# A change to a kernel

A Trainium2 kernel in Tile. Each change is traced through the code before it is run; then its result is given, and at the end why.

## The kernel

This version passes the check below.

~~~python
from contextlib import ExitStack
import math
import concourse.bass as bass
import concourse.tile as tile
from concourse import mybir
from concourse.masks import make_identity
from concourse._compat import with_exitstack
F32 = mybir.dt.float32
F32R = mybir.dt.float32r
I32 = mybir.dt.int32
BF16 = mybir.dt.bfloat16
AF = mybir.ActivationFunctionType
ALU = mybir.AluOpType
P = 128
def group_tiles(n_nodes, n_free, nodes):
    q = nodes / n_nodes
    return math.ceil((nodes + n_free * q + 5.0 * math.sqrt(n_free * q * (1.0 - q)) + 1.0) / P)
@with_exitstack
def gnn_layer(ctx, tc, x, edges, w_self, w_rel, w_ffn1, w_ffn2, rows_in, bf1_in, out, n_edges):
    nc = tc.nc
    N, D = out.shape
    R = w_rel.shape[0]
    F = w_ffn1.shape[1]
    NT = -(-n_edges // P)
    NB = -(-N // P)
    NP = NB * P
    OFF = NP - N
    KD = D // P
    KF = F // P
    EPS = 1e-5
    GN = 30
    NG = -(-N // GN)
    GK = R * GN
    tiles = [group_tiles(N, n_edges - N, min(GN, N - g * GN)) for g in range(NG)]
    GT = tiles[0]
    t0 = [sum(tiles[:g]) for g in range(NG + 1)]
    T = t0[-1]
    FAR = 4096.0
    PE, DVE, ACT, SP = (mybir.EngineType.PE, mybir.EngineType.DVE, mybir.EngineType.Activation,
                        mybir.EngineType.SP)
    const = ctx.enter_context(tc.tile_pool(name="const", bufs=1))
    work = ctx.enter_context(tc.tile_pool(name="work", bufs=2))
    edge = ctx.enter_context(tc.tile_pool(name="edge", bufs=3))
    dram = ctx.enter_context(tc.tile_pool(name="dram", bufs=1, space=bass.MemoryType.DRAM))
    ps = ctx.enter_context(tc.tile_pool(name="ps", bufs=4, space=bass.MemoryType.PSUM))
    ps_acc = ctx.enter_context(tc.tile_pool(name="ps_acc", bufs=2, space=bass.MemoryType.PSUM))
    ps_agg = ctx.enter_context(tc.tile_pool(name="ps_agg", bufs=1, space=bass.MemoryType.PSUM))
    ps_one = ctx.enter_context(tc.tile_pool(name="ps_one", bufs=1, space=bass.MemoryType.PSUM))
    early_stack = ctx.enter_context(ExitStack())
    early = early_stack.enter_context(tc.tile_pool(name="early", bufs=1))
    xs = const.tile([P, NB, D], F32, name="xs")
    ed = const.tile([P, NT, 4], I32, name="ed")
    eg = const.tile([P, NG * GT, 4], I32, name="eg")
    wr_sb = const.tile([P, R, KD, D], F32, name="wr_sb")
    brel = const.tile([R + 1, D], F32, name="brel")
    rows = const.tile([P, 5 * D], F32, name="rows")
    ws_sb = early.tile([P, KD, D], F32, name="ws_sb")
    bf1 = const.tile([P, KF], F32, name="bf1")
    w1_sb = const.tile([P, KD, F], F32, name="w1_sb")
    def load_x(b0, b1):
        nc.sync.dma_start(xs[:, b0:b1, :], x[b0 * P:b1 * P, :].rearrange("(b p) d -> p b d", p=P))
    def load_rows(to, n0, n1):
        nc.sync.dma_start(to, bass.AP(tensor=rows_in.tensor, offset=rows_in.offset + n0,
                                      ap=[[0, P], [1, n1 - n0]]))
    def load_group(g, e0):
        nc.sync.dma_start(
            eg[:, t0[g]:t0[g + 1], :].rearrange("p t c -> p (t c)"),
            edges[bass.ds(e0, tiles[g] * P), :].rearrange("(p t) c -> p (t c)", p=P))
    load_x(0, 1)
    load_x(1, 3)
    load_x(3, NB)
    nc.sync.dma_start(ed, edges[0:NT * P, :].rearrange("(p t) c -> p t c", p=P))
    load_group(0, 0)
    nc.sync.dma_start(ws_sb, w_self.rearrange("(k p) n -> p k n", p=P))
    nc.sync.dma_start(brel, rows_in[:, 0:(R + 1) * D].rearrange("o (r d) -> (o r) d", r=R + 1))
    nc.sync.dma_start(bf1, bf1_in)
    def later_loads():
        load_rows(rows, (R + 1) * D, (R + 6) * D)
        nc.sync.dma_start(w1_sb, w_ffn1.rearrange("(k p) f -> p k f", p=P))
    g1_bc, b1_bc, g2_bc, b2_bc, bf2_bc = (rows[:, i * D:(i + 1) * D] for i in range(5))
    ident = const.tile([P, P], F32, name="ident")
    make_identity(nc, ident)
    ones = const.tile([P, 1], F32, name="ones")
    nc.vector.memset(ones, 1.0)
    half = const.tile([P, 1], F32, name="half")
    nc.vector.memset(half, -0.5)
    rs_col = const.tile([P, 1], F32, name="rs_col")
    nc.vector.memset(rs_col, -8192.0)
    key_row = const.tile([P, P], F32, name="key_row")
    nc.gpsimd.iota(key_row, pattern=[[1, P]], base=0, channel_multiplier=0,
                   allow_small_or_imprecise_dtypes=True)
    base_row = const.tile([P, NG * GT], F32, name="base_row")
    nc.gpsimd.iota(base_row, pattern=[[GN, NG], [0, GT]], base=0, channel_multiplier=0,
                   allow_small_or_imprecise_dtypes=True)
    def variance(in_, name):
        st = work.tile([P, 6], F32, tag="bn", name=f"st_{name}")
        nc.vector.bn_stats(st, in_)
        mv = work.tile([P, 2], F32, tag="mv", name=f"mv_{name}", bufs=6)
        nc.vector.bn_aggr(mv, st)
        t = work.tile([P, 3], F32, tag="rs", name=f"rs_{name}", bufs=6)
        nc.vector.tensor_scalar(t[:, 0:1], mv[:, 1:2], EPS, None, op0=ALU.add)
        return mv[:, 0:1], t
    RS = -8192.0
    def rsqrt_scaled(t):
        v, y, a = (t[:, j:j + 1] for j in range(3))
        nc.vector.tensor_scalar(y.bitcast(I32), v.bitcast(I32), 1, None, op0=ALU.logical_shift_right)
        nc.vector.tensor_scalar(y.bitcast(I32), y.bitcast(I32), -1.0, float(0x5F3759DF),
                                op0=ALU.mult, op1=ALU.add)
        for three in (3.0, 12.0, 768.0):
            nc.vector.scalar_tensor_tensor(a, y, v, y, op0=ALU.mult, op1=ALU.mult)
            nc.vector.scalar_tensor_tensor(y, a, three, y, op0=ALU.subtract, op1=ALU.mult)
        return y
    def rsqrt_pow(t, scale):
        v, y = t[:, 0:1], t[:, 1:2]
        nc.gpsimd.tensor_tensor(y, v, half, op=ALU.pow)
        if scale:
            nc.gpsimd.tensor_tensor(y, y, rs_col, op=ALU.mult)
        return y
    def transposed(dest, in_, name):
        p = ps.tile([P, KD, P], F32, tag="ps", name=f"tp_{name}")
        for k in range(KD):
            nc.tensor.transpose(p[:, k, :], in_[:, k * P:(k + 1) * P], ident)
        nc.scalar.copy(dest, p)
    def store_block(to, i, rows_):
        if i > 0:
            nc.sync.dma_start(to[i * P - OFF:(i + 1) * P - OFF, :], rows_)
            return
        whole = (P - OFF) // 16 * 16
        nc.sync.dma_start(to[0:whole, :], rows_[OFF:OFF + whole])
        nc.sync.dma_start(to[whole:P - OFF, :], rows_[OFF + whole:])
    z = const.tile([P, NB, D], F32, name="z")
    hT = early.tile([P, KD, NP], F32, name="hT")
    h_dram = dram.tile([N, D], F32, name="h_dram")
    z_kept = dram.tile([NP, D], F32, name="z_kept")
    def pre_norm(i, mean, t):
        rstd = rsqrt_pow(t, False)
        nb_ = work.tile([P, 1], F32, tag="nb", name=f"nb_{i}", bufs=4)
        nc.vector.tensor_scalar(nb_, mean, rstd, -1.0, op0=ALU.mult, op1=ALU.mult)
        nc.scalar.activation(z[:, i, :], xs[:, i, :], AF.Relu, bias=nb_, scale=rstd)
        store_block(h_dram, i, z[:, i, :])
    def self_part(i):
        p = ps.tile([P, D], F32, tag="ps", name=f"pz_{i}")
        for k in range(KD):
            nc.tensor.matmul(p, hT[:, k, i * P:(i + 1) * P], ws_sb[:, k, :],
                             start=(k == 0), stop=(k == KD - 1))
        nc.vector.tensor_add(z[:, i, :], p, z[:, i, :])
        nc.sync.dma_start(z_kept[i * P:(i + 1) * P, :], z[:, i, :])
    begin = const.tile([1, NG], I32, name="begin")
    def count_below():
        dst = early.tile([P, NT], F32, name="dst")
        nc.vector.tensor_copy(dst, ed[:, :, 1])
        lt = early.tile([P, NG, NT], BF16, name="lt")
        limits = base_row.rearrange("p (g t) -> p g t", t=GT)[:, :, 0:1]
        nc.vector.tensor_tensor(lt, dst.unsqueeze(1).to_broadcast([P, NG, NT]),
                                limits.to_broadcast([P, NG, NT]), op=ALU.is_lt)
        cnt = early.tile([P, NG], F32, name="cnt")
        nc.vector.reduce_sum(cnt, lt, axis=mybir.AxisListType.X)
        return cnt
    def begins(cnt):
        p = ps.tile([P, D], F32, tag="ps", name="pbegin")
        nc.tensor.matmul(p[0:1, :NG], ones, cnt, start=True, stop=True)
        nc.vector.tensor_copy(begin, p[0:1, :NG])
    def load_groups():
        for g in range(1, NG):
            load_group(g, nc.sync.value_load(begin[0:1, g:g + 1], min_val=0, max_val=n_edges))
            if g % 3 == 2 and 0 < g // 3 <= R:
                r = g // 3 - 1
                nc.sync.dma_start(wr_sb[:, r], w_rel[r].rearrange("(k p) n -> p k n", p=P))
    fl = const.tile([P, 2, NG * GT], F32, name="fl")
    key = const.tile([P, NG * GT], F32, name="key")
    bad = const.tile([P, NG * GT], F32, name="bad")
    wgt = eg[:, :, 3].bitcast(F32)
    def edge_columns(ga, gb):
        s = slice(t0[ga], t0[gb])
        d0, typ = fl[:, 0, s], fl[:, 1, s]
        nc.vector.tensor_copy(fl[:, :, s], eg[:, s, 1:3].rearrange("p t c -> p c t"))
        nc.vector.tensor_sub(d0, d0, base_row[:, s])
        nc.vector.tensor_scalar(bad[:, s], d0, 0.0, None, op0=ALU.is_lt)
        nc.vector.scalar_tensor_tensor(bad[:, s], d0, GN - 0.5, bad[:, s], op0=ALU.is_gt, op1=ALU.add)
        nc.vector.scalar_tensor_tensor(key[:, s], typ, float(GN), d0, op0=ALU.mult, op1=ALU.add)
        nc.vector.scalar_tensor_tensor(key[:, s], bad[:, s], FAR, key[:, s], op0=ALU.mult, op1=ALU.add)
    n_out = const.tile([1, 1], I32, name="n_out")
    def count_outside():
        cnt = const.tile([P, 1], F32, name="n_bad")
        nc.vector.reduce_sum(cnt, bad[:, :T], axis=mybir.AxisListType.X)
        p = ps.tile([P, D], F32, tag="ps", name="pcnt")
        nc.tensor.matmul(p[0:1, 0:1], ones, cnt, start=True, stop=True)
        nc.vector.tensor_scalar(n_out, p[0:1, 0:1], -float(T * P - n_edges), None, op0=ALU.add)
    Q = R + 2
    rdeg = const.tile([P, NB], F32, name="rdeg")
    wsT = const.tile([R + 1, NP], F32, name="wsT")
    NS = (NG + 1) * GN
    sums_dram = dram.tile([Q, NS], F32, name="sums_dram")
    def weight_hots(ga, gb):
        a, b = t0[ga], t0[gb]
        n = b - a
        d0, typ, w = fl[:, 0, a:b], fl[:, 1, a:b], wgt[:, a:b]
        oc = early.tile([P, n, GN], BF16, tag="oc", name=f"oc_{ga}", bufs=2)
        nc.vector.tensor_tensor(oc, d0.unsqueeze(2).to_broadcast([P, n, GN]),
                                key_row[:, :GN].unsqueeze(1).to_broadcast([P, n, GN]), op=ALU.is_equal)
        w3 = early.tile([P, n, 3], BF16, tag="w3", name=f"w3_{ga}")
        rest = early.tile([P, n], F32, tag="rest", name=f"rest_{ga}")
        nc.vector.tensor_copy(w3[:, :, 0], w)
        nc.vector.tensor_sub(rest, w, w3[:, :, 0])
        nc.vector.tensor_copy(w3[:, :, 1], rest)
        nc.vector.tensor_sub(w3[:, :, 2], rest, w3[:, :, 1])
        th = early.tile([P, n, R], BF16, tag="th", name=f"th_{ga}")
        nc.vector.tensor_tensor(th, typ.unsqueeze(2).to_broadcast([P, n, R]),
                                key_row[:, :R].unsqueeze(1).to_broadcast([P, n, R]), op=ALU.is_equal)
        wt = early.tile([P, n, 3, R], BF16, tag="wt", name=f"wt_{ga}", bufs=2)
        nc.vector.tensor_tensor(wt, w3.unsqueeze(3).to_broadcast([P, n, 3, R]),
                                th.unsqueeze(2).to_broadcast([P, n, 3, R]), op=ALU.mult)
        return ga, gb, oc, wt
    def weight_sums(pw, ga, gb, oc, wt):
        for g in range(ga, gb):
            for t in range(t0[g], t0[g + 1]):
                nc.tensor.matmul(pw[:GN, g * 3 * R:(g + 1) * 3 * R], oc[:, t - t0[ga], :],
                                 wt[:, t - t0[ga]].rearrange("p q r -> p (q r)"),
                                 start=(t == t0[g]), stop=(t == t0[g + 1] - 1))
    def weight_end(pw):
        w3 = early.tile([GN, NG, 3, R], F32, name="w3_all")
        nc.vector.tensor_copy(w3, pw[:GN, :NG * 3 * R].rearrange("c (g q r) -> c g q r", q=3, r=R))
        dg = early.tile([GN, Q, NG + 1], F32, name="dg")
        nc.vector.memset(dg, 0.0)
        ws, deg = dg[:, 0:R, 1:], dg[:, R, 1:]
        nc.vector.tensor_add(w3[:, :, 1, :], w3[:, :, 1, :], w3[:, :, 2, :])
        nc.vector.tensor_add(ws, w3[:, :, 0, :].rearrange("c g r -> c r g"),
                             w3[:, :, 1, :].rearrange("c g r -> c r g"))
        nc.vector.reduce_sum(deg, ws.rearrange("c r g -> c g r"), axis=mybir.AxisListType.X)
        nc.vector.tensor_scalar(dg[:, R, :], dg[:, R, :], 1.0, None, op0=ALU.max)
        nc.vector.reciprocal(dg[:, R + 1, :], dg[:, R, :])
        nc.sync.dma_start(sums_dram.rearrange("q (g c) -> c q g", c=GN), dg)
        nc.sync.dma_start(wsT, sums_dram[0:R + 1, GN - OFF:GN - OFF + NP])
        nc.sync.dma_start(rdeg, sums_dram[R + 1, GN - OFF:GN - OFF + NP].rearrange("(b p) -> p b", p=P))
    def bias_part(b, wsT_b):
        p = ps.tile([P, D], F32, tag="ps", name=f"pb_{b}")
        nc.tensor.matmul(p, wsT_b, brel, start=True, stop=True)
        nc.vector.scalar_tensor_tensor(z[:, b, :], p, rdeg[:, b:b + 1], z[:, b, :], op0=ALU.mult, op1=ALU.add)
    def first_norm(b, agg, pool_pow=False):
        zi = z[:, b, :]
        nc.vector.scalar_tensor_tensor(zi, agg, rdeg[:, b:b + 1], zi, op0=ALU.mult, op1=ALU.add)
        mean, t = variance(zi, f"z{b}")
        a = work.tile([P, D], F32, tag="hn", name=f"za_{b}")
        nc.vector.scalar_tensor_tensor(a, zi, mean, g1_bc, op0=ALU.subtract, op1=ALU.mult)
        rstd = rsqrt_pow(t, True) if pool_pow else rsqrt_scaled(t)
        x1 = work.tile([P, D], F32, tag="x1", name=f"x1_{b}")
        nc.vector.scalar_tensor_tensor(x1, a, rstd, b1_bc, op0=ALU.mult, op1=ALU.add)
        nc.vector.tensor_add(zi, x1, bf2_bc)
        return x1
    def feed_forward(i, x1T, w2_sb, late, pool_pow=False):
        gT = late.tile([P, KF, P], F32, tag="gT", name=f"gT_{i}")
        po = []
        def up(f):
            pu = ps.tile([P, D], F32, tag="ps", name=f"pu_{i}_{f}")
            for k in range(KD):
                nc.tensor.matmul(pu[:, :P], w1_sb[:, k, f * P:(f + 1) * P], x1T[:, k, :],
                                 start=(k == 0), stop=(k == KD - 1))
            nc.scalar.activation(gT[:, f, :], pu[:, :P], AF.Gelu, bias=bf1[:, f:f + 1])
        def down(f):
            if f == 0:
                po.append(ps.tile([P, D], F32, tag="ps", name=f"po_{i}"))
            for f_ in (f, f + 1):
                nc.tensor.matmul(po[0], gT[:, f_, :], w2_sb[:, f_, :],
                                 start=(f_ == 0), stop=(f_ == KF - 1))
            if f + 2 < KF:
                return
            y = late.tile([P, D], F32, tag="y", name=f"y_{i}", bufs=2)
            nc.vector.tensor_add(y, po[0], z[:, i, :])
            mean, t = variance(y, f"y{i}")
            a = work.tile([P, D], F32, tag="hn", name=f"ya_{i}")
            nc.vector.scalar_tensor_tensor(a, y, mean, g2_bc, op0=ALU.subtract, op1=ALU.mult)
            rstd = rsqrt_pow(t, True) if pool_pow else rsqrt_scaled(t)
            o = late.tile([P, D], F32, tag="o", name=f"o_{i}", bufs=2)
            nc.vector.scalar_tensor_tensor(o, a, rstd, xs[:, i, :], op0=ALU.mult, op1=ALU.add)
            store_block(out, i, o)
        return ([lambda f=f: up(f) for f in range(KF)] + [lambda f=f: down(f) for f in range(0, KF, 2)])
    yT, acc, ohs, agg = {}, {}, {}, {}
    G = (GT + 1) // 2
    MS = 12
    DIRECT = 36
    def group_of(n):
        return (n - OFF) // GN
    def yT_of(b):
        if b not in yT:
            yT[b] = edge.tile([P, KD, R, P], F32, tag="yT", name=f"yT_{b}", bufs=2)
            if b == 0:
                nc.gpsimd.memset(yT[b][:, :, :, :OFF], 0.0)
        return yT[b]
    def edge_tile(g, t):
        at = t - t0[g]
        ms = edge.tile([P, D], F32, tag="ms", name=f"ms_{t}", bufs=MS)
        nc.gpsimd.indirect_dma_start(out=ms, out_offset=None, in_=h_dram[:, :],
                                     in_offset=bass.IndirectOffsetOnAxis(ap=eg[:, t, 0:1], axis=0))
        w = wgt[:, t:t + 1]
        whole = t < DIRECT and t % 2 == 1
        hi = edge.tile([P, D], F32 if whole else F32R, tag="hi", name=f"hi_{t}")
        nc.scalar.activation(hi, ms, AF.Copy, scale=w)
        parts = [hi]
        if not whole:
            lo = edge.tile([P, D], F32R, tag="lo", name=f"lo_{t}")
            nc.vector.scalar_tensor_tensor(lo, ms, w, hi.bitcast(F32), op0=ALU.mult, op1=ALU.subtract)
            parts.append(lo)
        if at % G == 0:
            n = min(G, tiles[g] - at)
            ohs[g] = edge.tile([P, G, GK], F32R, tag="oh", name=f"oh_{t}", bufs=4)
            nc.vector.tensor_tensor(ohs[g][:, :n, :], key[:, t:t + n].unsqueeze(2).to_broadcast([P, n, GK]),
                                    key_row[:, :GK].unsqueeze(1).to_broadcast([P, n, GK]), op=ALU.is_equal)
        if at == 0:
            acc[g] = ps_acc.tile([P, D], F32, tag="acc", name=f"acc{g}")
        oh = ohs[g][:, at % G, :]
        for part in parts:
            nc.tensor.matmul(acc[g][:GK, :], oh.bitcast(F32) if whole else oh, part,
                             start=(at == 0 and part is hi), stop=(at == tiles[g] - 1 and part is parts[-1]))
        if at == tiles[g] - 1:
            y = edge.tile([P, D], F32, tag="ysum", name=f"ysum_{g}", bufs=2)
            nc.scalar.copy(y[:GK], acc[g][:GK, :])
            return y
    def turn(g, y):
        p = ps.tile([P, KD, GK], F32, tag="ps", name=f"py_{g}")
        for k in range(KD):
            nc.tensor.transpose(p[:, k, :], y[:GK, k * P:(k + 1) * P], ident[:GK, :GK])
        p4 = p.rearrange("p k (r c) -> p k r c", r=R)
        n0 = OFF + g * GN
        n1 = min(n0 + GN, NP)
        for b in range(n0 // P, (n1 - 1) // P + 1):
            a0, a1 = max(n0, b * P), min(n1, (b + 1) * P)
            nc.scalar.copy(yT_of(b)[:, :, :, a0 - b * P:a1 - b * P], p4[:, :, :, a0 - n0:a1 - n0])
    def through_w(b, i):
        if i == 0:
            agg[b] = ps_agg.tile([P, D], F32, tag="agg", name=f"agg{b}")
        for q in (2 * i, 2 * i + 1):
            nc.tensor.matmul(agg[b], yT[b][:, q % KD, q // KD, :], wr_sb[:, q // KD, q % KD, :],
                             start=(q == 0), stop=(q == R * KD - 1))
    late = w2_sb = None
    pw = ps_one.tile([P, D], F32, tag="one", name="pw")
    def begin_late():
        nonlocal late, w2_sb
        early_stack.close()
        late = ctx.enter_context(tc.tile_pool(name="late", bufs=1))
        w2_sb = late.tile([P, KF, D], F32, name="w2_sb")
        nc.sync.dma_start(w2_sb, w_ffn2.rearrange("(k p) n -> p k n", p=P))
    with tc.manual_schedule(engines={PE, DVE, ACT, SP}):
        stats = variance(xs[:, 0, :], "x0")
        for i in range(NB):
            pre_norm(i, *stats)
            if i + 1 < NB:
                stats = variance(xs[:, i + 1, :], f"x{i + 1}")
            if i > 0:
                transposed(hT[:, :, (i - 1) * P:i * P], z[:, i - 1, :], f"h{i - 1}")
        transposed(hT[:, :, (NB - 1) * P:], z[:, NB - 1, :], f"h{NB - 1}")
        edge_columns(0, 1)
        cnt = count_below()
    now = 10.0
    waiting = []
    entered = 0
    def at(ready, rank, cost, step):
        nonlocal entered
        waiting.append((ready, rank, entered, cost, step))
        entered += 1
    def run_until(t):
        nonlocal now
        while waiting:
            ripe = [v for v in waiting if v[0] <= now]
            if now >= t and t < 1e8:
                return
            if not ripe:
                now = min(t, min(v[0] for v in waiting))
                if now >= t:
                    return
                continue
            v = min(ripe, key=lambda v: v[1:3])
            waiting.remove(v)
            now += v[3]
            v[4]()
    def chain(ready, rank, steps):
        (cost, after, step), rest = steps[0], steps[1:]
        def go():
            step()
            if rest:
                chain(now + after, rank, rest)
        at(ready, rank, cost, go)
    def block_steps(b):
        box = {}
        last = b == NB - 1
        def norm():
            box["x1"] = first_norm(b, agg[b], pool_pow=last)
        def turn_x1():
            x1T = late.tile([P, KD, P], F32, tag="x1T", name=f"x1T_{b}", bufs=2)
            transposed(x1T, box["x1"], f"x1_{b}")
            nc.vector.tensor_add(xs[:, b, :], xs[:, b, :], b2_bc)
            box["ff"] = feed_forward(b, x1T, w2_sb, late, pool_pow=last)
        return ([(1.75, 0.0, lambda i=i: through_w(b, i)) for i in range(R * KD // 2)]
                + [(0.0, 12.0 if not last else 7.0, norm), (0.7, 1.5, turn_x1)]
                + [(0.9, 0.0 if s < KF - 1 else 1.0, lambda s=s: box["ff"][s]()) for s in range(KF)]
                + [(1.75, 0.0, lambda s=s: box["ff"][KF + s]()) for s in range(KF // 2)])
    with tc.manual_schedule(engines={PE, SP}):
        cut = [0, 5, 10, 15, NG]
        hots = []
        columns = 1
        def columns_until(g):
            nonlocal columns
            while columns <= g:
                to = min(NG, 2 * columns + 1)
                edge_columns(columns, to)
                columns = to
        def hot(i):
            columns_until(cut[i + 1] - 1)
            hots.append(weight_hots(cut[i], cut[i + 1]))
        def weights_done():
            weight_end(pw)
            count_outside()
            begin_late()
            for g_bc in (g1_bc, g2_bc):
                nc.vector.tensor_scalar(g_bc, g_bc, 1.0 / RS, None, op0=ALU.mult)
            for b in range(NB):
                at(now + 8.0, 0, 0.9, lambda b=b: bias_part(b, wsT[:, b * P:(b + 1) * P]))
        for i in range(2):
            self_part(i)
        begins(cnt)
        load_groups()
        later_loads()
        now = 22.0
        chain(now, 3, [(3.5, 0.0, lambda i=i: self_part(i)) for i in range(2, NB)])
        for i in range(4):
            at(29.0 + 10.0 * i, 0, 0.0, lambda i=i: hot(i))
            at(36.0 + 10.0 * i, 0, 0.04 * (t0[cut[i + 1]] - t0[cut[i]]), lambda: weight_sums(pw, *hots.pop(0)))
        at(36.0 + 10.0 * 3, 1, 0.0, weights_done)
        landed = 20.0
        for g in range(NG):
            for t in range(t0[g], t0[g + 1]):
                columns_until(min(NG - 1, g + (t - t0[g] > GT // 2)))
                run_until(landed)
                y = edge_tile(g, t)
                now = max(now, landed) + (0.9 if t < DIRECT and t % 2 else 0.45)
                landed = max(landed + 1.3, now - 0.45 + 1.3 - (MS - 3) * 1.3)
                if y is not None:
                    at(now + 1.6, 0, 0.8, lambda g=g, y=y: turn(g, y))
                    for b in range(NB):
                        if group_of((b + 1) * P - 1) == g:
                            chain(now + 5.0, 1, block_steps(b))
        run_until(1e9)
    some_out = nc.values_load(n_out[0:1, 0:1], min_val=0, max_val=2 * P * NT)
    with tc.If(some_out > 0):
        for b in range(NB):
            ext = [edge.tile([P, D], F32, tag="ms", name=f"ext_{b}_{r}", bufs=MS) for r in range(R)]
            ext_w = const.tile([P, R + 1], F32, name=f"ext_w{b}")
            for r in range(R):
                nc.vector.memset(ext[r], 0.0)
            nc.vector.memset(ext_w, 0.0)
            nc.sync.dma_start(z[:, b, :], z_kept[b * P:(b + 1) * P, :])
            with tc.For_i(0, NT, 1) as j:
                gi = const.tile([P, 4], I32, tag="gi", name=f"gi{b}")
                nc.vector.tensor_copy(gi, ed[:, bass.ds(j, 1), :].rearrange("p t c -> p (t c)"))
                gf = const.tile([P, 2], F32, tag="gf", name=f"gf{b}")
                nc.vector.tensor_copy(gf, gi[:, 1:3])
                nc.vector.tensor_scalar(gf[:, 0:1], gf[:, 0:1], float(OFF - b * P), None, op0=ALU.add)
                gm = work.tile([P, D], F32, tag="hn", name=f"gm{b}")
                nc.gpsimd.indirect_dma_start(
                    out=gm, out_offset=None, in_=h_dram[:, :],
                    in_offset=bass.IndirectOffsetOnAxis(ap=gi[:, 0:1], axis=0))
                for r in range(R):
                    gw = const.tile([P, 1], F32, tag="gw", name=f"gw{b}_{r}")
                    nc.vector.tensor_scalar(gw, gf[:, 1:2], float(r), gi[:, 3:4].bitcast(F32),
                                            op0=ALU.is_equal, op1=ALU.mult)
                    go = const.tile([P, P], F32, tag="go", name=f"go{b}_{r}")
                    nc.vector.tensor_scalar(go, key_row, gf[:, 0:1], gw, op0=ALU.is_equal, op1=ALU.mult)
                    pg = ps_one.tile([P, D], F32, tag="one", name=f"pg{b}_{r}")
                    nc.tensor.matmul(pg, go, gm, start=True, stop=True)
                    nc.vector.tensor_add(ext[r], ext[r], pg)
                    pn = ps.tile([P, D], F32, tag="ps", name=f"pn{b}_{r}")
                    nc.tensor.matmul(pn[:, 0:1], go, ones, start=True, stop=True)
                    nc.vector.tensor_add(ext_w[:, r:r + 1], ext_w[:, r:r + 1], pn[:, 0:1])
            deg = ext_w[:, R:R + 1]
            nc.vector.reduce_sum(deg, ext_w[:, 0:R], axis=mybir.AxisListType.X)
            nc.vector.tensor_scalar(deg, deg, 1.0, None, op0=ALU.max)
            nc.vector.reciprocal(rdeg[:, b:b + 1], deg)
            pt = ps.tile([P, D], F32, tag="ps", name=f"pt{b}")
            nc.tensor.transpose(pt[:R + 1, :P], ext_w, ident)
            nc.vector.tensor_copy(wsT[:, b * P:(b + 1) * P], pt[:R + 1, :P])
            bias_part(b, wsT[:, b * P:(b + 1) * P])
            yT[b] = edge.tile([P, KD, R, P], F32, tag="yT", name=f"yT_{b}_again", bufs=2)
            for r in range(R):
                transposed(yT[b][:, :, r, :], ext[r], f"ext_{b}_{r}")
            for i in range(R * KD // 2):
                through_w(b, i)
            x1 = first_norm(b, agg[b])
            x1T = late.tile([P, KD, P], F32, tag="x1T", name=f"x1T_{b}_again", bufs=2)
            transposed(x1T, x1, f"x1_{b}_again")
            for step in feed_forward(b, x1T, w2_sb, late):
                step()
_WS = ["L0_gnn_W_self", "L0_gnn_W_rel", "L0_gnn_W_ffn1", "L0_gnn_W_ffn2"]
_ROWS = ["L0_gnn_b_rel", "L0_gnn_b_self", "L0_gnn_ln1_g", "L0_gnn_ln1_b", "L0_gnn_ln2_g",
         "L0_gnn_ln2_b", "L0_gnn_b_ffn2"]
_OUTS = [((625, 512), "float32")]
def kernel(**inputs):
    import numpy as _np
    import concourse.bacc as _bacc
    from concourse.bass_utils import run_bass_kernel_spmd as _run
    nc = _bacc.Bacc("TRN2", target_bir_lowering=False, num_devices=1)
    a = {k: _np.ascontiguousarray(v) for k, v in inputs.items()}
    n_nodes = a["x"].shape[0]
    n_edges = a["src"].shape[0]
    edges = _np.stack([a["src"], a["dst"], a["edge_type_4"], a["edge_weight"].view(_np.int32)], axis=1)
    none = _np.array([[0, 4000, 0, 0]], _np.int32)
    edges = _np.concatenate([edges, _np.repeat(none, 16 * P, axis=0)])
    x = _np.concatenate([_np.zeros((-n_nodes % P, a["x"].shape[1]), a["x"].dtype), a["x"]])
    rows = _np.concatenate([a[k].reshape(-1) for k in _ROWS])[None]
    bf1 = _np.ascontiguousarray(a["L0_gnn_b_ffn1"].reshape(-1, P).T)
    arrays, args = {}, []
    for name, v in [("x", x), ("edges", edges), *((k, a[k]) for k in _WS), ("rows", rows), ("bf1", bf1)]:
        arrays[f"in_{name}_dram"] = v
        args.append(nc.dram_tensor(f"in_{name}_dram", v.shape, mybir.dt.from_np(v.dtype), kind="ExternalInput").ap())
    for i, (shape, dtype) in enumerate(_OUTS):
        dt = mybir.dt.from_np(_np.dtype(dtype))
        args.append(nc.dram_tensor(f"out_{i}_dram", shape, dt, kind="ExternalOutput").ap())
    with tile.TileContext(nc) as tc:
        gnn_layer(tc, *args, n_edges)
    r = _run(nc, [arrays], core_ids=[0])
    return r.results[0]["out_0_dram"]
~~~

## The check

Each version is built for the chip and then run in the instruction-level simulator with its race detector on. The run must end, and the outputs must be finite and agree with the reference within bounds. A version can fail by a data race, a semaphore race, a deadlock, NaN or inf, wrong values, a read of memory that it has not written, or a refusal by the build. The simulator fills memory that was never written with NaN and refuses most reads of bytes that still belong to an earlier tile. Tile gives a tile its slot at its first write; tiles of one tag take their slots in the order in which the code first writes them, while other ready work may be reordered; a deadlock over slots is found when the kernel is built.

## Change 1, to the kernel above

~~~diff
--- before.py
+++ after.py
@@ -74,9 +74,6 @@
     nc.sync.dma_start(ws_sb, w_self.rearrange("(k p) n -> p k n", p=P))
     nc.sync.dma_start(brel, rows_in[:, 0:(R + 1) * D].rearrange("o (r d) -> (o r) d", r=R + 1))
     nc.sync.dma_start(bf1, bf1_in)
-    def later_loads():
-        load_rows(rows, (R + 1) * D, (R + 6) * D)
-        nc.sync.dma_start(w1_sb, w_ffn1.rearrange("(k p) f -> p k f", p=P))
     g1_bc, b1_bc, g2_bc, b2_bc, bf2_bc = (rows[:, i * D:(i + 1) * D] for i in range(5))
     ident = const.tile([P, P], F32, name="ident")
     make_identity(nc, ident)
@@ -144,7 +141,6 @@
             nc.tensor.matmul(p, hT[:, k, i * P:(i + 1) * P], ws_sb[:, k, :],
                              start=(k == 0), stop=(k == KD - 1))
         nc.vector.tensor_add(z[:, i, :], p, z[:, i, :])
-        nc.sync.dma_start(z_kept[i * P:(i + 1) * P, :], z[:, i, :])
     begin = const.tile([1, NG], I32, name="begin")
     def count_below():
         dst = early.tile([P, NT], F32, name="dst")
@@ -160,12 +156,32 @@
         p = ps.tile([P, D], F32, tag="ps", name="pbegin")
         nc.tensor.matmul(p[0:1, :NG], ones, cnt, start=True, stop=True)
         nc.vector.tensor_copy(begin, p[0:1, :NG])
-    def load_groups():
-        for g in range(1, NG):
-            load_group(g, nc.sync.value_load(begin[0:1, g:g + 1], min_val=0, max_val=n_edges))
-            if g % 3 == 2 and 0 < g // 3 <= R:
-                r = g // 3 - 1
-                nc.sync.dma_start(wr_sb[:, r], w_rel[r].rearrange("(k p) n -> p k n", p=P))
+    loaded = 1
+    def load_later(t, ms):
+        nonlocal loaded
+        def after_tile(to, from_):
+            nc.vector.tensor_copy(to[:, 0:1], ms[:, 0:1])
+            nc.sync.dma_start(to, from_)
+        if t in LOADS_WR:
+            r = LOADS_WR.index(t)
+            for k in range(KD):
+                after_tile(wr_sb[:, r, k, :], w_rel[r, k * P:(k + 1) * P, :])
+        if t in LOADS_G:
+            i = LOADS_G.index(t)
+            loaded = min(NG, i * 4 + 5)
+            for g in range(i * 4 + 1, loaded):
+                load_group(g, nc.sync.value_load(begin[0:1, g:g + 1], min_val=0, max_val=n_edges))
+        if t in LOADS_W1:
+            k = LOADS_W1.index(t)
+            after_tile(w1_sb[:, k, :], w_ffn1[k * P:(k + 1) * P, :])
+        if t in LOADS_W2:
+            f = LOADS_W2.index(t) * 2
+            for f_ in (f, f + 1):
+                after_tile(w2_sb[:, f_, :], w_ffn2[f_ * P:(f_ + 1) * P, :])
+    LOADS_G = [-1, 6, 12, 18, 24]
+    LOADS_WR = [3, 9, 15, 21]
+    LOADS_W1 = [27, 30, 33, 36]
+    LOADS_W2 = [45, 48, 51, 54]
     fl = const.tile([P, 2, NG * GT], F32, name="fl")
     key = const.tile([P, NG * GT], F32, name="key")
     bad = const.tile([P, NG * GT], F32, name="bad")
@@ -311,6 +327,7 @@
         for part in parts:
             nc.tensor.matmul(acc[g][:GK, :], oh.bitcast(F32) if whole else oh, part,
                              start=(at == 0 and part is hi), stop=(at == tiles[g] - 1 and part is parts[-1]))
+        load_later(t, ms)
         if at == tiles[g] - 1:
             y = edge.tile([P, D], F32, tag="ysum", name=f"ysum_{g}", bufs=2)
             nc.scalar.copy(y[:GK], acc[g][:GK, :])
@@ -338,7 +355,7 @@
         early_stack.close()
         late = ctx.enter_context(tc.tile_pool(name="late", bufs=1))
         w2_sb = late.tile([P, KF, D], F32, name="w2_sb")
-        nc.sync.dma_start(w2_sb, w_ffn2.rearrange("(k p) n -> p k n", p=P))
+        load_rows(rows, (R + 1) * D, (R + 6) * D)
     with tc.manual_schedule(engines={PE, DVE, ACT, SP}):
         stats = variance(xs[:, 0, :], "x0")
         for i in range(NB):
@@ -400,7 +417,8 @@
         def columns_until(g):
             nonlocal columns
             while columns <= g:
-                to = min(NG, 2 * columns + 1)
+                to = min(loaded, 2 * columns + 1)
+                assert to > columns
                 edge_columns(columns, to)
                 columns = to
         def hot(i):
@@ -410,6 +428,8 @@
             weight_end(pw)
             count_outside()
             begin_late()
+            for i in range(NB):
+                nc.sync.dma_start(z_kept[i * P:(i + 1) * P, :], z[:, i, :])
             for g_bc in (g1_bc, g2_bc):
                 nc.vector.tensor_scalar(g_bc, g_bc, 1.0 / RS, None, op0=ALU.mult)
             for b in range(NB):
@@ -417,8 +437,7 @@
         for i in range(2):
             self_part(i)
         begins(cnt)
-        load_groups()
-        later_loads()
+        load_later(-1, None)
         now = 22.0
         chain(now, 3, [(3.5, 0.0, lambda i=i: self_part(i)) for i in range(2, NB)])
         for i in range(4):
~~~

### Trace

1. Hunks in order.
- `later_loads` removed: the `rows` load and the whole-tile `w1_sb` load leave this place.
- `self_part` loses its `z_kept` store.
- `load_groups` becomes `load_later(t, ms)`: `eg` groups in fours, `wr_sb`, `w1_sb`, `w2_sb` in slices, each slice after a DVE copy from `ms`; counter `loaded`.
- `edge_tile` calls `load_later(t, ms)` after its matmuls.
- `begin_late` keeps the `w2_sb` allocation, drops its DMA, loads `rows`.
- `columns_until` is capped by `loaded` and gains `assert to > columns`.
- `weights_done` stores all of `z` to `z_kept`.
- The prologue calls `load_later(-1, None)`.

2. Sizes. N=625, D=512, so NB=5, OFF=15, KD=4, NG=21. `edge_type_4` and `LOADS_WR` give R=4. F and `n_edges` are not printed. `tiles[g]` depends on `n_edges`. The passing `base_row[:, s]` is sliced by `t0` while laid out in steps of GT, so `t0[g]` = g·GT for all full groups. GT stays a variable below.

3. Growth of `loaded`. The call with t=-1 gives i=0, `loaded`=5, groups 1..4; -1 is in no other list, so `ms=None` is untouched. Then t=6 gives 9 (groups 5..8), t=12 gives 13, t=18 gives 17, t=24 gives 21. All 20 groups are covered once. Each value takes effect at the end of `edge_tile(g, t)`.

4. The clock. For tile t the loop runs `run_until(landed)`, then `edge_tile`, then `landed = max(landed + 1.3, now - 0.45 + 1.3 - 11.7)`. Start: `landed`=20, `now`=22. The second term is `now` − 10.85. `run_until` returns once `now >= t`, so `now` exceeds `landed` by one step cost plus the tile costs.
- t=0: landed 20.0, returns at once, now 22.45.
- t=1: 21.3, now 23.35. t=2: 22.6, now 23.8.
- t=3: 23.9; now 23.8 is lower, `self_part(2)` runs, now 27.3, then 28.2.
- t=4: 25.2, now 28.65. t=5: 26.5, now 29.55. t=6: 27.8, now 30.0; `loaded`=9.
- t=7: 29.1, now 30.9. t=8: 30.4, now 31.35.
- t=9: 31.7; now is lower, so waiting steps run.
The gap stays far under 10.85 here, giving `landed` = 20 + 1.3·t on entry to tile t.

5. `hot(0)`, ready at 29. Can it ask for a group not yet loaded? It calls `columns_until(4)`. From `columns`=1: to=min(loaded,3)=3, then min(loaded,7). With `loaded`≥5 at any time, `to` exceeds 4 and the loop ends. It runs at t=9 at the earliest by step 4 (unless a `turn` shifts the order), with `loaded`=9, so `columns`=7.

6. `hot(1)`, ready at 39, calls `columns_until(9)` and needs `loaded`≥10, which holds after `edge_tile` of t=12. A step runs only when `now < landed` and its ready time ≤ `now`, so `landed` > 39, that is 1.3·t > 19, t ≥ 15. On entry to t=15, `loaded`=13. From `columns`=7: to=min(13,15)=13 > 7. The assert holds.

7. `hot(2)`, ready at 49, needs group 14, `loaded`≥15, true after t=18. `landed` > 49 needs t ≥ 23, where `loaded`=17: to=min(17,27)=17. `hot(3)`, ready at 59, needs group 20 and `loaded`=21, true after t=24; `landed` > 59 needs t ≥ 31. Could the second term move `landed` ahead? That needs `now` about 12 ahead of `landed`, and the largest step is 3.5 or 0.04·5·GT. The main loop's own `columns_until(g + ...)` asks for at most group t/GT+1, under `loaded` for GT ≥ 2. No assertion fires here, and `edge_columns` reads only loaded groups.

8. `w2_sb` at t=45, 48, 51, 54. Is it allocated by then? `weights_done` is ready at 66, rank 1, so `landed` > 66 at t ≥ 36; it shares rank 1 with block chains but entered earlier, and `min` picks by (rank, entered). It should run near t=36 to 38, ahead of 45 (landed 78.5). `load_later` is a closure over the enclosing `w2_sb`, which `begin_late` rebinds through `nonlocal`, so the name resolves to the tile.

9. Coverage of `w2_sb`. `LOADS_W2` has four entries, each giving f and f+1: slices 0..7. `w2_sb` is `[P, KF, D]`, and `down` reads f_ up to KF−1. KF is not printed, so it is bounded from space. Per partition in `const`: `xs` 10 KiB, `z` 10, `wr_sb` 32, `rows` 10, `brel` 2, `w1_sb` 2·KF KiB. `edge`: `ms` 24, `hi` 6, `lo` 6, `yT` 16, `ysum` 4, `oh` 4·G·480 B. `work`: 8. `late`: `w2_sb` 2·KF, `gT` KF/2, `y`, `o`, `x1T` 12. The fixed part is 140 KiB plus `oh` and small tiles. KF=16 adds 72, giving 212 before `oh`, over the roughly 208 KiB the Trainium skill (SBUF — State Buffer) gives as usable. KF=8 adds 36 and fits. So KF=8 is consistent with the passing build, and slices 0..7 cover the tile.

10. Order of writes before first reads, in code order, which is what Tile tracks. Block 0 starts when g = `group_of(127)` = 112//30 = 3 ends, at t=4·GT−1, ready `now`+5. `through_w(0, i)` reads `wr_sb[:, q // KD, q % KD, :]`; the last slice is written at t=21. `first_norm` reads `rdeg` and `g1_bc`; in the passing code `rdeg` already comes from `weights_done`, and the clock is unchanged by the diff, so `norm` of block 0 follows `weights_done` (time ≥ 66, t ≥ 36). `rows` is loaded in `begin_late`, before the `1.0 / RS` scaling, and so before `norm`.

11. With that bound: eight `through_w` steps cost 14, so they start no earlier than about 52 if the passing order is tight, t ≈ 24, past 21. `turn_x1` follows `norm` by 12: time ≥ 78, t ≥ 45. `up(0)` comes at ≥ 80 and reads `w1_sb`, complete at t=36. `down(0)` follows eight steps of 0.9 and more: ≥ 88, t ≥ 53, reading slices 0, 1 from t=45. `down(6)` is 5.25 later plus tile costs: ≥ 93.5, t ≥ 57, after t=54 writes slices 6, 7. `feed_forward` binds `w2_sb` at `turn_x1`, after allocation. The margin is thin only at the smallest GT; T must exceed 54, true for 21 groups with GT ≥ 3, and step 10 implies GT of about 5 or more.

12. `after_tile`. `tensor_copy(to[:, 0:1], ms[:, 0:1])` is fp32 SBUF to SBUF on DVE, legal. The DMA overwrites the same column, a write after write on one tile that Tile orders by a semaphore; the Trainium skill (DMA: Bandwidth & Descriptors) states that waits occur on the issuing sequencer, so SP stalls until `ms_t` lands. Can that cycle? SP order is fixed as code order. The gather of `ms_t` needs `h_dram` and `eg` of its group, both issued earlier on SP, and an `ms` slot freed by the readers of an earlier tile, all earlier in code. The `w2_sb` slot needs `early` released, whose readers all precede `begin_late`. Every wait points backward in code order.

13. `z_kept`. Are all `self_part` steps done by `weights_done`? Rank 3 steps 2, 3, 4 are ripe from 22 on and run whenever nothing else is ripe; `self_part(2)` ran at t=3, the others in the idle time before 66. They read `hT` of `early`, which the passing code closes at the same point. `bias_part` is queued after the stores, `first_norm` comes later, so `z_kept` holds the same values, and the later writes to `z` wait on the DMA reads.

14. Weighing. No assertion, uncovered slice or cycle was found. The unprinted KF and GT are the open points, and both bounds favour the change. The riskiest new access is `down` reading `w2_sb[:, f_, :]`, closed by `LOADS_W2 = [45, 48, 51, 54]` lying ahead of block 0's down steps. The version is expected to pass.

Verdict before the run: it passes the check (chance of passing: 73 in 100).

### Result

The version passed the check.

## Why change 1 passed

A near version read memory that it had not written, or went out of bounds:

~~~text
RuntimeError: Attempt to read data for sbuf tensor eg_83 (id: 8) accessed memory that's partially uninitialized
~~~

From that version to this one:

~~~diff
--- before.py
+++ after.py
@@ -157,5 +157,7 @@
         nc.tensor.matmul(p[0:1, :NG], ones, cnt, start=True, stop=True)
         nc.vector.tensor_copy(begin, p[0:1, :NG])
+    loaded = 1
     def load_later(t, ms):
+        nonlocal loaded
         def after_tile(to, from_):
             nc.vector.tensor_copy(to[:, 0:1], ms[:, 0:1])
@@ -167,5 +169,6 @@
         if t in LOADS_G:
             i = LOADS_G.index(t)
-            for g in range(i * 4 + 1, min(NG, i * 4 + 5)):
+            loaded = min(NG, i * 4 + 5)
+            for g in range(i * 4 + 1, loaded):
                 load_group(g, nc.sync.value_load(begin[0:1, g:g + 1], min_val=0, max_val=n_edges))
         if t in LOADS_W1:
@@ -415,5 +418,6 @@
             nonlocal columns
             while columns <= g:
-                to = min(NG, 2 * columns + 1)
+                to = min(loaded, 2 * columns + 1)
+                assert to > columns
                 edge_columns(columns, to)
                 columns = to
~~~

The weak place is `edge_columns`, which copies `eg[:, s, 1:3]` for whole ranges of groups. In the original kernel `load_groups()` stood ahead of the tile loop, so every such read followed its load. The change spreads the loads over t=-1, 6, 12, 18, 24, so that `loaded` becomes 5, 9, 13, 17, 21.

The rule comes from the code and the message: a group's `load_group` must stand before the read in code order, or the read meets unwritten bytes. The line that keeps this is `to = min(loaded, 2 * columns + 1)`.

The near version had `min(NG, 2 * columns + 1)`, which steps `columns` through 3, 7, 15, 21. `hot(1)` is ready at 39 and can run from t=15, where `landed` is 39.5. Its `columns_until(9)` then calls `edge_columns(7, 15)`, while groups 13 and 14 are loaded only at t=18. That is likely the read in "eg_83 ... partially uninitialized"; the message names no instruction, and GT is not printed. With the cap the call is `edge_columns(7, 13)`.

The pass is the simulator's; the chip is not run. Nothing printed shows whether the `tc.If(some_out > 0)` branch, the only reader of `z_kept`, was taken.

The trace in hindsight. Step 6 decided it: "to=min(13,15)=13" is the place where the near version likely broke. No conclusion is found false, but two details are. Step 7's `0.04·5·GT` is not the largest `weight_sums` cost: the last cut, 15 to NG=21, spans six groups. That step is ready at 66 and entered after `hot(3)`, so the bound on `loaded` stands. Step 13's "ripe from 22 on" holds only for `self_part(2)`, since `chain` queues each next step after the previous one has run. Step 14 named `w2_sb` as the riskiest access, whereas the near version failed on `eg`.

Step 9 rested on the unprinted F: its sum excludes KF=16 but does not test 10, 12 or 14. The pass settles KF=8. Step 11's "about 52" was a guess, since tile costs fall between the `through_w` steps; the pass settles that the `wr_sb`, `w1_sb` and `w2_sb` slices precede their reads. Step 13's "the others in the idle time" was not traced, and the values in `z_kept` stay untested unless the fallback branch ran.

To carry over. When one up-front load of a tile is split into pieces issued later in a loop, check every reader that runs ahead in ranges, such as a doubling `columns_until`, for the upper end of its range against the pieces already issued at that point in code order.
